# Selective-scan block over reordered tokens, followed by a gated expert layer

A Trainium2 kernel in raw Bass, and a series of changes to it. Each change is traced through the code, then its result is given.

Five engine programs run side by side: `sync` moves plain tensors, `pool` scatters and gathers token rows and sums parts of the scan, `act` evaluates functions, `pe` multiplies, and `dve` does the remaining elementwise work. After a setup that loads weights and builds masks, a first loop over the batch normalises, projects and convolves the tokens and scatters them as rows to `rows_d`. A second loop over `CHUNKS` runs the scan and stores to `y_d`, and a third loop over the batch gathers those rows and runs the expert layer. Order between engines comes from counting semaphores: a `Signal` turns a loop index and a step into the count to wait for, and `Steps` counts the vector engine's own instructions in the same way. Paired signals such as `b_full` and `b_free` hand a PSUM bank from the matrix engine to its reader and back.

## The inputs

The reference program's inputs, by name, type and shape:

~~~text
x: float32 [8, 256, 32, 32]
L0_conv_in_proj_w: float32 [768, 256]
L0_conv_in_proj_b: float32 [768]
L0_conv_dw_w: float32 [256, 1, 3]
L0_conv_dw_b: float32 [256]
L0_conv_dbc_w: float32 [34, 256]
L0_conv_dbc_b: float32 [34]
L0_conv_A_log: float32 [2, 8]
L0_conv_Dparam: float32 [2]
L0_conv_mobius: float32 [2, 4]
L0_conv_out_proj_w: float32 [256, 256]
L0_conv_out_proj_b: float32 [256]
L0_ffn_gate_w: float32 [256, 8]
L0_ffn_gate_b: float32 [8]
L0_ffn_expert_w: float32 [8, 256, 256]
L0_ffn_expert_b: float32 [8, 256]
~~~

## The kernel

This version passes the check below. Parts that the changes do not touch are left out, as marked.

~~~python
from contextlib import ExitStack
import concourse.bass as bass
from concourse import mybir
F32 = mybir.dt.float32
F32R = mybir.dt.float32r
I32 = mybir.dt.int32
U32 = mybir.dt.uint32
ALU = mybir.AluOpType
ACT = mybir.ActivationFunctionType
AX = mybir.AxisListType
P = 128
SUB = 64
BIG = 1e30
GATE_MIN = 0.1
class Signal:
    def __init__(self, sem, per):
        self.sem, self.per = sem, per
    def at(self, unit, k):
        return unit * self.per + k
class Steps:
    def __init__(self, engine, signal, unit):
        self.engine, self.signal, self.unit, self.k = engine, signal, unit, 0
    def did(self, instruction):
        instruction.then_inc(self.signal.sem, 1)
        self.k += 1
    def settle(self):
        self.engine.wait_ge(self.signal.sem, self.signal.at(self.unit, self.k))
    def end(self):
        assert self.k == self.signal.per, (self.k, self.signal.per)
def metaformer(nc, x, in_w, in_b, dw_w, dw_b, dbc_w, dbc_b, a_log, d_par, mobius, out_w, out_b,
               gate_w, gate_b, exp_w, exp_b, out):
    NB, C, H, W = x.shape
    N = H * W
    HEADS, S = a_log.shape
    E = gate_w.shape[1]
    KC = C // P
    NT = N // P
    MI = in_w.shape[0] // P
    GB = 4
    NG = NB // GB
    ST = HEADS * GB
    R = 1 + 2 * S
    RW = P + R
    HALF = N // 2
    TPH = HALF // P
    assert HEADS == KC == 2 and S == 8 and ST * SUB == 512 and P == 2 * S * ST and HALF == 512
    x_v = x.rearrange("b (k p) h w -> b p k (h w)", p=P)
    out_v = out.rearrange("b (k p) h w -> b p k (h w)", p=P)
    rows_d = nc.dram_tensor("rows_scratch", (NG * NT, ST, P, RW), F32).ap()
    y_d = nc.dram_tensor("y_scratch", (NG * NT, ST, P, P), F32).ap()
    rg_d = nc.dram_tensor("res_gate_scratch", (NB, P, 2 * KC * N), F32).ap()
    bc_d = nc.dram_tensor("bc_scratch", (2, S * ST, 6, P + SUB), F32).ap()
    with ExitStack() as ctx:
        def sb(name, shape, dt=F32):
            return ctx.enter_context(nc.sbuf_tensor(name, shape, dt))
        def sem(name):
            return ctx.enter_context(nc.semaphore(name))
        def signal(name, per):
            return Signal(sem(name), per)
        ctx.enter_context(nc.allow_non_contiguous_dma(reason="biases and small weights by channel"))
        win = [sb(f"win{v}", [P, KC, MI * P], F32R) for v in "hl"]
        wout = [sb(f"wout{v}", [P, KC, C], F32R) for v in "hl"]
        wexp = [sb(f"wexp{v}", [P, E * KC, C], F32R) for v in "hl"]
        wgate = [sb(f"wgate{v}", [P, KC, E], F32R) for v in "hl"]
        wdbc = sb("wdbc", [P, KC, HEADS * R])
        inb = sb("inb", [P, MI])
        dww = sb("dww", [P, KC, 3])
        dwb = sb("dwb", [P, KC])
        outb = sb("outb", [P, KC])
        dbcb = sb("dbcb", [P, HEADS, R])
        acol = sb("acol", [P, HEADS, S])
        abc = sb("abc", [P, S, ST])
        dpar = sb("dpar", [P, HEADS])
        gateb = sb("gateb", [P, E])
        expb = sb("expb", [E, C])
        dbcraw = sb("dbcraw", [HEADS * R, C])
# ... lines 77 to 128 left out
        bank = [ctx.enter_context(nc.psum_tensor(f"bank{i}", [P, 512], F32)) for i in range(8)]
        win_raw = xin[:, :, :].rearrange("p k n -> p (k n)")[:, 0:MI * C].rearrange("p (m c) -> p m c", c=C)
        wout_raw = xin[:, :, :].rearrange("p k n -> p (k n)")[:, MI * C:(MI + KC) * C].rearrange("p (m c) -> p m c", c=C)
        wexp_raw = ee[:, :, :].rearrange("p s n -> p (s n)").rearrange("p (j c) -> p j c", c=C)
        srow = [ysb[h][:, :, :].rearrange("p s n -> p (s n)") for h in range(HEADS)]
        junk = sm[:, :, :].rearrange("p s n -> p (s n)")
        cx = xf[:, 0, 0:12 * HEADS * NT].rearrange("p (q h t) -> p q h t", h=HEADS, t=NT)
        racc = xf[:, 1, 0:HEADS * NT * 4].rearrange("p (h t q) -> p h t q", h=HEADS, q=4)
        z = ssm[:, :, 0:HALF]
        tcm = ssm[:, :, HALF:2 * HALF]
        ttm = xf[:, 0, :].rearrange("p (t c) -> p t c", c=C)
        xn3 = xf[:, 1, :].rearrange("p (t c) -> p t c", c=C)
        zh, zl = (v[:, :, 0:HALF] for v in (xh, xl))
        x3h, x3l = (v[:, :, HALF:2 * HALF] for v in (xh, xl))
        osb = stage[:, :, :].rearrange("p t c -> p (t c)")[:, 0:KC * HALF].rearrange("p (k n) -> p k n", k=KC)
        small_in, win_in, wexp_in = sem("small_in"), sem("win_in"), sem("wexp_in")
        pool_setup = sem("pool_setup")
        parted = sem("parted")
        weights_t = sem("weights_t")
        scores_t = sem("scores_t")
        act_setup = sem("act_setup")
        dve_setup = Signal(sem("dve_setup"), 0)
        det_ready = sem("det_ready")
        score_ready = sem("score_ready")
        srow_ready = sem("srow_ready")
        setup_done = sem("setup_done")
        rank_done = sem("rank_done")
        pads_done = sem("pads_done")
        xin_ready = signal("xin_ready", 16)
        tb_full = [signal(f"tb_full{i}", 8) for i in range(2)]
        tb_free = [signal(f"tb_free{i}", 8) for i in range(2)]
        stats_done = signal("stats_done", 1)
        std_done = signal("std_done", 1)
        xn_ready = signal("xn_ready", NT)
        xh_ready = signal("xh_ready", 4)
        mm_full = [signal(f"mm_full{i}", MI) for i in range(2)]
        mm_used = [signal(f"mm_used{i}", MI) for i in range(2)]
        gate_ready = signal("gate_ready", 1)
        tap_ready = signal("tap_ready", KC)
        conv_ready = signal("conv_ready", KC)
        xf_ready = signal("xf_ready", KC)
        idx_ready = signal("idx_ready", 1)
        scattered = signal("scattered", 16 * HEADS * NT)
        rg_stored = signal("rg_stored", 16)
        dve1 = signal("dve1", 2 * NT + 2 + KC)
        xr_ready = [signal(f"xr_ready{i}", 16) for i in range(2)]
        dve2 = signal("dve2", 16)
        neg_ready = signal("neg_ready", 1)
        exp_neg = signal("exp_neg", 1)
        u_ready = signal("u_ready", 1)
        ln_u = signal("ln_u", 1)
        dt_ready = signal("dt_ready", 1)
        bt_ready = signal("bt_ready", 1)
        dtri_ready = signal("dtri_ready", 1)
        a_full = signal("a_full", 7)
        a_free = signal("a_free", 7)
        b_full = signal("b_full", 5)
        b_free = signal("b_free", 5)
        args_ready = signal("args_ready", 1)
        exp_args = signal("exp_args", 1)
        w_ready = signal("w_ready", 1)
        rows_hi = signal("rows_hi", 4)
        bc_stored = signal("bc_stored", 16)
        rl_ready = signal("rl_ready", 64)
        dist_ready = signal("dist_ready", 1)
        e_ready = signal("e_ready", S * HEADS)
        tree = signal("tree", 2)
        k_ready = signal("k_ready", 2)
        sy_full = [signal(f"sy_full{i}", 2) for i in range(2)]
        sy_free = [signal(f"sy_free{i}", 2) for i in range(2)]
        h_ready = signal("h_ready", 2)
        y_stored = [signal(f"y_stored{i}", 16) for i in range(2)]
        rg3_ready = signal("rg3_ready", 16)
        x3_ready = signal("x3_ready", 16)
        gathered = signal("gathered", 16 * HEADS * NT)
        idx3_ready = signal("idx3_ready", 2)
        t3_full = [signal(f"t3_full{i}", 5) for i in range(2)]
        t3_free = [signal(f"t3_free{i}", 5) for i in range(2)]
        m3_full = [signal(f"m3_full{i}", 10) for i in range(2)]
        m3_free = [signal(f"m3_free{i}", 10) for i in range(2)]
        z_ready = signal("z_ready", KC)
        zh_ready = signal("zh_ready", KC)
        zl_ready = signal("zl_ready", KC)
        t_ready = signal("t_ready", KC)
        stats3 = signal("stats3", 1)
        std3 = signal("std3", 1)
        xn3_ready = signal("xn3_ready", TPH)
        x3h_ready = signal("x3h_ready", KC)
        soft_in = signal("soft_in", 1)
        soft_exp = signal("soft_exp", 1)
        w3_ready = signal("w3_ready", 1)
        ffn_done = signal("ffn_done", 1)
        out_stored = signal("out_stored", 16)
        dve3 = signal("dve3", 2 * TPH + TPH * (E // 2) + 9)
        block = ctx.enter_context(nc.Block())
        CHUNKS = NG * NT
        A_BANK, B_BANK, SY_BANK = 4, 5, 6
        def bc(ap, axis, n):
            shape = list(ap.shape)
            shape.insert(axis, n)
            return ap.unsqueeze(axis).broadcast_to(shape)
        def part_waits(engine):
            engine.sem_inc(parted, 1)
        def split3(hi_lo_w, hi_lo_x):
            return ((hi_lo_w[0], hi_lo_x[0]), (hi_lo_w[0], hi_lo_x[1]), (hi_lo_w[1], hi_lo_x[0]))
        @block.sync
        def _(sync):
            sync.dma_start(win_raw, in_w.rearrange("(m p) c -> p m c", p=P)).then_inc(win_in, 16)
            sync.dma_start(wout_raw, out_w.rearrange("(m p) c -> p m c", p=P)).then_inc(win_in, 16)
            sync.dma_start(dbcraw[:, :], dbc_w).then_inc(win_in, 16)
            for dst, src in (
                (mob[:, :, :].rearrange("p h q -> p (h q)"), mobius.rearrange("h q -> (h q)").partition_broadcast(P)),
                (inb[:, :], in_b.rearrange("(m p) -> p m", p=P)),
                (dww[:, :, :], dw_w.rearrange("(k p) o t -> p k (o t)", p=P)),
                (dwb[:, :], dw_b.rearrange("(k p) -> p k", p=P)),
                (outb[:, :], out_b.rearrange("(k p) -> p k", p=P)),
                (dbcb[:, :, :].rearrange("p h r -> p (h r)"), dbc_b.partition_broadcast(P)),
                (acol[:, :, :].rearrange("p h s -> p (h s)"), a_log.rearrange("h s -> (h s)").partition_broadcast(P)),
                (dpar[:, :], d_par.partition_broadcast(P)),
                (gateb[:, :], gate_b.partition_broadcast(P)),
                (gateraw[:, :, :], gate_w.rearrange("(k p) e -> p k e", p=P)),
                (expb[:, :], exp_b),
            ):
                sync.dma_start(dst, src).then_inc(small_in, 16)
            sync.dma_start(wexp_raw, exp_w.rearrange("e (k p) d -> p (e k) d", p=P)).then_inc(wexp_in, 16)
            sync.wait_ge(weights_t, 6)
            with sync.Fori(0, NB) as b:
                sync.wait_ge(tb_full[1].sem, tb_full[1].at(b, 0))
                sync.dma_start(xin[:, :, :], x_v[b]).then_inc(xin_ready.sem, 16)
                sync.wait_ge(gate_ready.sem, gate_ready.at(b, 1))
                sync.dma_start(rg_d[b], rg[:, :, :].rearrange("p k n -> p (k n)")).then_inc(rg_stored.sem, 16)
            sync.wait_ge(scattered.sem, scattered.at(NB, 0))
            with sync.Fori(0, CHUNKS // 2) as u:
                for par in range(2):
                    q = 2 * u + par
                    sync.wait_ge(sy_free[1].sem, sy_free[1].at(q, 0))
                    sync.dma_start(xr[par][:, :, :], rows_d[q].rearrange("s r c -> r s c")).then_inc(
                        xr_ready[par].sem, 16)
                    sync.wait_ge(a_free.sem, a_free.at(q, 2))
                    sync.dma_start(bc_d[par], r6[:, :, :].bitcast(F32)).then_inc(bc_stored.sem, 16)
                    sync.wait_ge(bc_stored.sem, bc_stored.at(q, 16))
                    part_waits(sync)
                    sync.wait_ge(b_full.sem, b_full.at(q, 0))
                    for g in range(4):
                        sync.dma_start(rl[32 * g:32 * g + 6, :, :].bitcast(F32),
                                       bc_d[par, 16 * g:16 * g + 16].rearrange("q r c -> r q c")).then_inc(
                            rl_ready.sem, 16)
                    sync.wait_ge(sy_free[0].sem, sy_free[0].at(q, 2))
                    sync.wait_ge(sy_free[1].sem, sy_free[1].at(q, 2))
                    sync.dma_start(y_d[q].rearrange("s r c -> r s c"), ysb[par][:, :, :]).then_inc(
                        y_stored[par].sem, 16)
            sync.wait_ge(rg_stored.sem, rg_stored.at(NB, 0))
            with sync.Fori(0, NB) as b:
                sync.wait_ge(z_ready.sem, z_ready.at(2 * b, 0))
                sync.dma_start(rg[:, :, :].rearrange("p k n -> p (k n)"), rg_d[b]).then_inc(rg3_ready.sem, 16)
                sync.wait_ge(t_ready.sem, t_ready.at(2 * b, 0))
                sync.dma_start(xin[:, :, :], x_v[b]).then_inc(x3_ready.sem, 16)
                for hf in range(2):
                    for k in range(KC):
                        sync.wait_ge(t3_free[k].sem, t3_free[k].at(2 * b + hf, 5))
                    sync.dma_start(out_v[b, :, :, hf * HALF:(hf + 1) * HALF], osb).then_inc(out_stored.sem, 16)
            sync.wait_ge(out_stored.sem, out_stored.at(2 * NB, 0))
        @block.gpsimd
        def _(pool):
            pool.memset(ident[:, :], 0.0).then_inc(pool_setup, 1)
            for m in (cumu, cuml, before):
                pool.memset(m[:, :], 1.0).then_inc(pool_setup, 1)
            pool.memset(same[:, :], 0.0).then_inc(pool_setup, 1)
            pool.memset(bw[:, :, :], 0.0).then_inc(pool_setup, 1)
            pool.memset(cw[:, :, :], 0.0).then_inc(pool_setup, 1)
            pool.memset(kbd[:, :, :], 0.0).then_inc(pool_setup, 1)
            pool.memset(r6[:, :, :].bitcast(F32), 0.0).then_inc(pool_setup, 1)
            pool.iota(itok[:, :], [[P, NT]], base=0, channel_multiplier=1).then_inc(pool_setup, 1)
            pool.iota(itile[:, :], [[1, NT]], base=0, channel_multiplier=0).then_inc(pool_setup, 1)
            pool.wait_ge(pool_setup, 11)
            pool.affine_select(out=ident[:, :], in_=ident[:, :], compare_op=ALU.not_equal, fill=1.0, base=0,
                               pattern=[[-1, P]], channel_multiplier=1).then_inc(pool_setup, 1)
            pool.affine_select(out=cumu[:, :], in_=cumu[:, :], compare_op=ALU.is_ge, fill=0.0, base=0,
                               pattern=[[1, P]], channel_multiplier=-1).then_inc(pool_setup, 1)
            for m in (cuml, before):
                pool.affine_select(out=m[:, :], in_=m[:, :], compare_op=ALU.is_ge, fill=0.0, base=-1,
                                   pattern=[[-1, P]], channel_multiplier=1).then_inc(pool_setup, 1)
            pool.wait_ge(pool_setup, 15)
            pool.memset(same[0:SUB, 0:SUB], 1.0).then_inc(pool_setup, 1)
            pool.wait_ge(pool_setup, 16)
            pool.memset(same[SUB:P, SUB:P], 1.0).then_inc(pool_setup, 1)
            pool.wait_ge(pool_setup, 17)
            pool.affine_select(out=cumu[:, SUB:P], in_=cumu[:, SUB:P], compare_op=ALU.is_ge, fill=0.0,
                               base=-SUB, pattern=[[0, SUB]], channel_multiplier=1).then_inc(pool_setup, 1)
            pool.affine_select(out=cuml[:, 0:SUB], in_=cuml[:, 0:SUB], compare_op=ALU.is_ge, fill=0.0,
                               base=SUB - 1, pattern=[[0, SUB]], channel_multiplier=-1).then_inc(pool_setup, 1)
            pool.memset(ssm[:, :, 0:1], 0.0).then_inc(pads_done, 1)
            pool.memset(ssm[:, :, N + 1:N + 2], 0.0).then_inc(pads_done, 1)
            pool.wait_ge(small_in, 16 * 11)
            pool.wait_ge(rank_done, 1)
            pool.wait_ge(pads_done, 2)
            with pool.Fori(0, NB) as b:
                pool.wait_ge(tb_full[1].sem, tb_full[1].at(b, 0))
                for k in range(KC):
                    for hf in range(2):
                        pool.wait_ge(mm_used[hf].sem, mm_used[hf].at(b, k + 1))
                    part_waits(pool)
                    pool.tensor_scalar(xf[:, k, :], ssm[:, k, 1:N + 1], dww[:, k, 1:2], dwb[:, k:k + 1],
                                       ALU.mult, ALU.add).then_inc(tap_ready.sem, 1)
                pool.wait_ge(idx_ready.sem, idx_ready.at(b, 1))
                for t in range(NT):
                    pool.wait_ge(tb_free[t % 2].sem, tb_free[t % 2].at(b, 4 + t // 2 + 1))
                    part_waits(pool)
                    for h in range(HEADS):
                        pool.indirect_dma_start(
                            out=rows_d.rearrange("q s r c -> (q s r) c"),
                            out_offset=bass.IndirectOffsetOnAxis(ap=idxu[:, h, t:t + 1], axis=0),
                            in_=stage[:, t, h * RW:(h + 1) * RW], in_offset=None).then_inc(scattered.sem, 16)
            with pool.Fori(0, CHUNKS) as q:
                pool.wait_ge(k_ready.sem, k_ready.at(q, 0))
                pool.wait_ge(b_free.sem, b_free.at(q, 5))
                pool.tensor_tensor(ee[:, 0:4, :], ee[:, 0:4, :], ee[:, 4:8, :], ALU.add).then_inc(tree.sem, 1)
                pool.wait_ge(tree.sem, tree.at(q, 1))
                pool.tensor_tensor(ee[:, 0:2, :], ee[:, 0:2, :], ee[:, 2:4, :], ALU.add).then_inc(tree.sem, 1)
                pool.wait_ge(tree.sem, tree.at(q, 2))
                pool.wait_ge(sy_full[1].sem, sy_full[1].at(q, 0))
                for i in range(2):
                    r = slice(SUB * i, SUB * i + SUB)
                    if i:
                        pool.wait_ge(k_ready.sem, k_ready.at(q, 1))
                    pool.tensor_tensor(kbd[r, :, r], ee[r, 0, :].rearrange("p (s n) -> p s n", s=ST),
                                       ee[r, 1, :].rearrange("p (s n) -> p s n", s=ST),
                                       ALU.add).then_inc(k_ready.sem, 1)
            for par in range(2):
                pool.wait_ge(y_stored[par].sem, y_stored[par].at(CHUNKS // 2, 0))
            with pool.Fori(0, NB) as b:
                pool.wait_ge(z_ready.sem, z_ready.at(2 * b, 0))
                pool.wait_ge(idx3_ready.sem, idx3_ready.at(b, 1))
                part_waits(pool)
                for t in range(NT):
                    for h in range(HEADS):
                        pool.indirect_dma_start(
                            out=xtm[:, t, h * P:(h + 1) * P], out_offset=None,
                            in_=y_d.rearrange("q s r c -> (q s r) c"),
                            in_offset=bass.IndirectOffsetOnAxis(ap=idxu[:, h, t:t + 1], axis=0)).then_inc(
                            gathered.sem, 16)
        @block.scalar
        def _(act):
            act.wait_ge(small_in, 16 * 11)
            act.activation(acol[:, :, :], acol[:, :, :], ACT.Exp).then_inc(act_setup, 1)
            act.wait_ge(wexp_in, 16)
            act.activation(wexp[0][:, :, :], wexp_raw, ACT.Copy).then_inc(act_setup, 1)
            act.wait_ge(det_ready, 1)
            act.activation(cx[:, 11, :, 0], cx[:, 10, :, 0], ACT.Sqrt).then_inc(act_setup, 1)
            act.wait_ge(pads_done, 2)
            with act.Fori(0, NB) as b:
                for f in range(4):
                    act.wait_ge(tb_full[f % 2].sem, tb_full[f % 2].at(b, f // 2 + 1))
                    act.activation(xtm[:, 2 * f:2 * f + 2, :].rearrange("p t c -> p (t c)"), bank[f % 2][:, :],
                                   ACT.Copy).then_inc(tb_free[f % 2].sem, 1)
                act.wait_ge(stats_done.sem, stats_done.at(b, 1))
                act.activation(std[:, :], mv[:, :, 1], ACT.Sqrt).then_inc(std_done.sem, 1)
                for f in range(4):
                    hf, k = f // 2, f % 2
                    act.wait_ge(tb_full[k].sem, tb_full[k].at(b, 2 + hf + 1))
# ... lines 389 to 403 left out
                for k in range(KC):
                    act.wait_ge(conv_ready.sem, conv_ready.at(b, k + 1))
                    act.activation(xf[:, k, :], xf[:, k, :], ACT.Silu).then_inc(xf_ready.sem, 1)
                act.wait_ge(scattered.sem, scattered.at(b, 0))
                for t in range(NT):
                    act.wait_ge(tb_full[t % 2].sem, tb_full[t % 2].at(b, 4 + t // 2 + 1))
# ... lines 410 to 412 left out
            with act.Fori(0, CHUNKS) as q:
# ... lines 414 to 433 left out
                act.wait_ge(dist_ready.sem, dist_ready.at(q, 1))
                act.wait_ge(k_ready.sem, k_ready.at(q, 0))
                for s in range(S):
                    for h in range(HEADS):
# ... lines 438 to 441 left out
            with act.Fori(0, 2 * NB) as v:
# ... lines 443 to 445 left out
                for m in range(KC):
                    act.wait_ge(m3_full[m].sem, m3_full[m].at(v, 1))
                    act.activation(tcm[:, m, :], bank[2 + m][:, :], ACT.Silu,
                                   bias=outb[:, m:m + 1]).then_inc(m3_free[m].sem, 1)
                for f in range(2):
                    act.wait_ge(t3_full[f].sem, t3_full[f].at(v, 2))
# ... lines 452 to 467 left out
        def _(pe):
            pe.wait_ge(pool_setup, 19)
            pe.wait_ge(win_in, 48)
            for k in range(KC):
# ... lines 472 to 532 left out
                        for k in range(KC):
                            last = pe.matmul(bank[t % 2][:, h * RW + P:(h + 1) * RW], xf[:, k, toks],
                                             wdbc[:, k, h * R:(h + 1) * R], start=(k == 0), stop=(k == KC - 1))
                    last.then_inc(tb_full[t % 2].sem, 1)
            with pe.Fori(0, CHUNKS // 2) as u:
                for par in range(2):
                    q = 2 * u + par
                    pe.wait_ge(dt_ready.sem, dt_ready.at(q, 1))
                    pe.wait_ge(a_free.sem, a_free.at(q, 0))
                    pe.matmul(bank[A_BANK][:, 0:ST], cumu[:, :], dt[:, :], start=True, stop=True)
                    pe.matmul(bank[A_BANK][:, ST:2 * ST], cuml[:, :], dt[:, :], start=True, stop=True).then_inc(
                        a_full.sem, 1)
                    pe.wait_ge(dtri_ready.sem, dtri_ready.at(q, 1))
                    pe.wait_ge(b_free.sem, b_free.at(q, 0))
                    pe.matmul(bank[B_BANK][:, :], same[:, :], dtri[:, :, :].rearrange("p s n -> p (s n)"),
                              start=True, stop=True).then_inc(b_full.sem, 1)
                    pe.wait_ge(a_free.sem, a_free.at(q, 1))
                    part_waits(pe)
                    pe.transpose(bank[A_BANK][0:S * ST, 0:P], bt[:, :, :].rearrange("p s t -> p (s t)"), ident[:, :])
                    pe.transpose(bank[A_BANK][0:S * ST, P:2 * P], ct[:, :, :].rearrange("p s t -> p (s t)"),
                                 ident[:, :]).then_inc(a_full.sem, 1)
                    pe.wait_ge(w_ready.sem, w_ready.at(q, 1))
                    pe.wait_ge(a_free.sem, a_free.at(q, 2))
                    pe.transpose(bank[A_BANK][:, 0:P], cw[:, :, :].rearrange("p i c -> p (i c)"), ident[:, :])
                    for i in range(2):
                        end = SUB * (i + 1)
                        last = pe.matmul(bank[A_BANK][SUB * i:end, P:P + 1], args[:, 0, :], ident[:, end - 1:end],
                                         start=True, stop=True)
                    last.then_inc(a_full.sem, 1)
                    for h in range(HEADS):
                        pe.wait_ge(sy_free[h].sem, sy_free[h].at(q, 0))
                        pe.matmul(bank[SY_BANK + h][:, :], bw[:, :, :].rearrange("p i c -> p (i c)"),
                                  xr[par][:, h * GB:(h + 1) * GB, 0:P], start=True, stop=True).then_inc(
                            sy_full[h].sem, 1)
# ... lines 567 to 577 left out
                    pe.wait_ge(h_ready.sem, h_ready.at(q, 1))
                    pe.wait_ge(k_ready.sem, k_ready.at(q, 2))
                    for h in range(HEADS):
                        pe.wait_ge(sy_free[h].sem, sy_free[h].at(q, 1))
# ... lines 582 to 588 left out
            with pe.Fori(0, NB) as b:
                pe.wait_ge(gathered.sem, gathered.at(b + 1, 0))
                for hf in range(2):
                    v = 2 * b + hf
# ... lines 593 to 663 left out
        def _(dve):
            own = Steps(dve, dve_setup, 0)
            def tt(out, a, b, op):
                own.did(dve.tensor_tensor(out, a, b, op))
                own.settle()
            def ts(out, a, s1, s2, op0, op1=ALU.bypass):
                own.did(dve.tensor_scalar(out, a, s1, s2, op0, op1))
                own.settle()
            dve.wait_ge(weights_t, 6)
            jobs = [(wdbc[:, :, :], bank[5][:, 0:KC * P].rearrange("p (k c) -> p k c", c=P)[:, :, 0:HEADS * R])]
            for dst, src in jobs:
                own.did(dve.tensor_copy(dst, src))
            for k in range(KC):
                for w, src in ((win[0][:, k, 0:512], bank[2 * k][:, :]),
                               (win[0][:, k, 512:MI * P], bank[2 * k + 1][:, 0:MI * P - 512]),
                               (wout[0][:, k, :], bank[4][:, k * C:(k + 1) * C])):
                    own.did(dve.tensor_copy(w, src))
            dve.wait_ge(small_in, 16 * 11)
            own.did(dve.tensor_copy(wgate[0][:, :, :], gateraw[:, :, :]))
            own.settle()
            for k in range(KC):
                for w, hi, src in ((win[1][:, k, 0:512], win[0][:, k, 0:512], bank[2 * k][:, :]),
                                   (win[1][:, k, 512:MI * P], win[0][:, k, 512:MI * P],
                                    bank[2 * k + 1][:, 0:MI * P - 512]),
                                   (wout[1][:, k, :], wout[0][:, k, :], bank[4][:, k * C:(k + 1) * C])):
                    own.did(dve.tensor_tensor(w, src, hi.bitcast(F32), ALU.subtract))
            own.did(dve.tensor_tensor(wgate[1][:, :, :], gateraw[:, :, :], wgate[0][:, :, :].bitcast(F32),
                                      ALU.subtract))
            dve.wait_ge(act_setup, 2)
            own.did(dve.tensor_tensor(wexp[1][:, :, :], wexp_raw, wexp[0][:, :, :].bitcast(F32), ALU.subtract))
            dve.wait_ge(pool_setup, 19)
            ts(acol[:, :, :], acol[:, :, :], -1.0, None, ALU.mult)
            own.did(dve.tensor_copy(abc[:, :, :].rearrange("p s (h b) -> p s h b", h=HEADS),
                                    bc(acol[:, :, :].rearrange("p h s -> p s h"), 3, GB)))
# ... lines 698 to 723 left out
            tt(mob[:, :, :], mob[:, :, :], bc(T2[:, :, 0], 2, 4), ALU.mult)
            def coef(i):
                return bc(mob[:, :, i], 2, NT)
            tt(NR, X, coef(0), ALU.mult)
            tt(NR, NR, coef(1), ALU.add)
# ... lines 729 to 776 left out
            own.settle()
            ts(idxb[:, 1, :], idxb[:, 1, :], float(GB * P), None, ALU.add)
            own.did(dve.memset(hs[0][0:SUB, :], 0.0))
            own.settle()
            dve.tensor_copy(idxf[:, :, :], idxb[:, :, :]).then_inc(rank_done, 1)
            dve.wait_ge(rank_done, 1)
            dve.memset(softs[:, :, :], 0.0).then_inc(setup_done, 1)
            eps_ln = 1e-6
            for g in range(NG):
                with dve.Fori(g * GB, (g + 1) * GB) as b:
                    own = Steps(dve, dve1, b)
                    for t in range(NT):
                        if t % 2 == 0:
                            f = t // 2
                            dve.wait_ge(tb_free[f % 2].sem, tb_free[f % 2].at(b, f // 2 + 1))
                        own.did(dve.bn_stats(bst[:, t, :], xtm[:, t, :]))
                    own.settle()
                    part_waits(dve)
                    for t in range(NT):
                        own.did(dve.bn_aggr(mv[:, t, :], bst[:, t, :]))
                    own.settle()
                    dve.tensor_scalar(mv[:, :, 1], mv[:, :, 1], eps_ln, None, ALU.add).then_inc(stats_done.sem, 1)
                    dve.wait_ge(std_done.sem, std_done.at(b, 1))
                    own.did(dve.reciprocal(rstd[:, :], std[:, :]))
                    own.settle()
                    for t in range(NT):
                        dve.tensor_scalar(xtm[:, t, :], xtm[:, t, :], mv[:, t, 0:1], rstd[:, t:t + 1], ALU.subtract,
                                          ALU.mult).then_inc(xn_ready.sem, 1)
                    dve.wait_ge(scattered.sem, scattered.at(b, 0))
                    dve.tensor_copy(idxu[:, :, :], idxf[:, :, :]).then_inc(idx_ready.sem, 1)
                    dve.wait_ge(idx_ready.sem, idx_ready.at(b, 1))
                    own.did(dve.tensor_scalar(idxf[:, :, :], idxf[:, :, :], float(P), None, ALU.add))
                    for f in range(4):
                        hf, k = f // 2, f % 2
# ... lines 811 to 929 left out
            for g in range(NG):
                with dve.Fori(g * GB, (g + 1) * GB) as b:
                    dve.wait_ge(gathered.sem, gathered.at(b, 0))
                    dve.wait_ge(idx3_ready.sem, idx3_ready.at(b, 0))
                    dve.tensor_copy(idxu[:, :, :], idxf[:, :, :]).then_inc(idx3_ready.sem, 1)
# ... lines 935 to 938 left out
                    for hf in range(2):
# ... lines 940 to 945 left out
                                t3_free[k].sem, 1)
                            dve.wait_ge(t3_free[k].sem, t3_free[k].at(v, 1))
                            dve.tensor_tensor(z[:, k, :], z[:, k, :], rg[:, k, cols], ALU.add).then_inc(
                                z_ready.sem, 1)
                        for k in range(KC):
                            dve.wait_ge(zh_ready.sem, zh_ready.at(v, k + 1))
                            dve.tensor_tensor(zl[:, k, :], z[:, k, :], zh[:, k, :].bitcast(F32),
                                              ALU.subtract).then_inc(zl_ready.sem, 1)
                        dve.wait_ge(x3_ready.sem, x3_ready.at(b, 16))
                        for k in range(KC):
                            dve.wait_ge(m3_free[k].sem, m3_free[k].at(v, 1))
                            dve.tensor_tensor(tcm[:, k, :], tcm[:, k, :], xin[:, k, cols], ALU.add).then_inc(
                                t_ready.sem, 1)
                        for i in range(TPH):
                            dve.wait_ge(t3_free[i // 2].sem, t3_free[i // 2].at(v, 2))
                            own.did(dve.bn_stats(bst[:, i, :], ttm[:, i, :]))
                        own.settle()
                        part_waits(dve)
                        for i in range(TPH):
                            own.did(dve.bn_aggr(mv[:, i, :], bst[:, i, :]))
                        own.settle()
                        dve.tensor_scalar(mv[:, 0:TPH, 1], mv[:, 0:TPH, 1], eps_t, None, ALU.add).then_inc(
                            stats3.sem, 1)
                        dve.wait_ge(std3.sem, std3.at(v, 1))
                        own.did(dve.reciprocal(rstd[:, 0:TPH], std[:, 0:TPH]))
                        own.settle()
                        for i in range(TPH):
                            dve.tensor_scalar(xn3[:, i, :], ttm[:, i, :], mv[:, i, 0:1], rstd[:, i:i + 1],
                                              ALU.subtract, ALU.mult).then_inc(xn3_ready.sem, 1)
                        for k in range(KC):
                            dve.wait_ge(x3h_ready.sem, x3h_ready.at(v, k + 1))
                            dve.tensor_tensor(x3l[:, k, :], bank[k][:, :], x3h[:, k, :].bitcast(F32),
                                              ALU.subtract).then_inc(t3_free[k].sem, 1)
                        dve.wait_ge(m3_full[0].sem, m3_full[0].at(v, 2))
                        dve.tensor_tensor(soft[:, 0], bank[2][:, 0:TPH * E].rearrange("p (t e) -> p t e", e=E),
                                          bc(gateb[:, :], 1, TPH), ALU.add).then_inc(m3_free[0].sem, 1)
                        dve.wait_ge(m3_free[0].sem, m3_free[0].at(v, 2))
                        own.did(dve.tensor_reduce(softs[:, 0, :], soft[:, 0], AX.X, ALU.max))
# ... lines 984 to 1034 left out
_INS = ['x', 'L0_conv_in_proj_w', 'L0_conv_in_proj_b', 'L0_conv_dw_w', 'L0_conv_dw_b', 'L0_conv_dbc_w',
        'L0_conv_dbc_b', 'L0_conv_A_log', 'L0_conv_Dparam', 'L0_conv_mobius', 'L0_conv_out_proj_w',
        'L0_conv_out_proj_b', 'L0_ffn_gate_w', 'L0_ffn_gate_b', 'L0_ffn_expert_w', 'L0_ffn_expert_b']
def kernel(**inputs):
# ... lines 1039 to 1044 left out
    for name in _INS:
        a = _np.ascontiguousarray(inputs[name])
        arrays[f"in_{name}"] = a
        args.append(nc.dram_tensor(f"in_{name}", a.shape, _mybir.dt.from_np(a.dtype), kind="ExternalInput").ap())
    out = nc.dram_tensor("out_0", inputs["x"].shape, _mybir.dt.float32, kind="ExternalOutput").ap()
    metaformer(nc, *args, out)
    r = _run(nc, [arrays], core_ids=[0])
    return r.results[0]["out_0"]
~~~

## The check

Each version is built for the chip and then run in the instruction-level simulator with its race detector on. The run must end, and the outputs must be finite and agree with the reference within bounds. A version can fail by a data race (a PSUM bank conflict among them), a semaphore race, a deadlock, NaN or inf, wrong values, a read of memory that it has not written, or a refusal by the build. The simulator fills memory that was never written with NaN and refuses most reads of bytes that still belong to an earlier tile.

## Change 1, to the kernel above

~~~diff
--- before.py
+++ after.py
@@ -13,20 +13,20 @@
 BIG = 1e30
 GATE_MIN = 0.1
 class Signal:
-    def __init__(self, sem, per):
-        self.sem, self.per = sem, per
+    def __init__(self, sem, per, start):
+        self.sem, self.per, self.start = sem, per, start
     def at(self, unit, k):
-        return unit * self.per + k
+        return unit * self.per + k + self.start
 class Steps:
-    def __init__(self, engine, signal, unit):
-        self.engine, self.signal, self.unit, self.k = engine, signal, unit, 0
+    def __init__(self, engine, counts, unit):
+        self.engine, self.counts, self.unit, self.k = engine, counts, unit, 0
     def did(self, instruction):
-        instruction.then_inc(self.signal.sem, 1)
+        instruction.then_inc(self.counts.sem, 1)
         self.k += 1
     def settle(self):
-        self.engine.wait_ge(self.signal.sem, self.signal.at(self.unit, self.k))
+        self.engine.wait_ge(self.counts.sem, self.counts.at(self.unit, self.k))
     def end(self):
-        assert self.k == self.signal.per, (self.k, self.signal.per)
+        assert self.k == self.counts.per, (self.k, self.counts.per)
 def metaformer(nc, x, in_w, in_b, dw_w, dw_b, dbc_w, dbc_b, a_log, d_par, mobius, out_w, out_b,
                gate_w, gate_b, exp_w, exp_b, out):
     NB, C, H, W = x.shape
@@ -55,8 +55,11 @@
             return ctx.enter_context(nc.sbuf_tensor(name, shape, dt))
         def sem(name):
             return ctx.enter_context(nc.semaphore(name))
-        def signal(name, per):
-            return Signal(sem(name), per)
+        counted = []
+        SMALL = 9
+        def signal(name, per, start=1):
+            counted.append(Signal(sem(name), per, start))
+            return counted[-1]
         ctx.enter_context(nc.allow_non_contiguous_dma(reason="biases and small weights by channel"))
         win = [sb(f"win{v}", [P, KC, MI * P], F32R) for v in "hl"]
         wout = [sb(f"wout{v}", [P, KC, C], F32R) for v in "hl"]
@@ -147,7 +150,7 @@
         weights_t = sem("weights_t")
         scores_t = sem("scores_t")
         act_setup = sem("act_setup")
-        dve_setup = Signal(sem("dve_setup"), 0)
+        dve_setup = signal("dve_setup", 0)
         det_ready = sem("det_ready")
         score_ready = sem("score_ready")
         srow_ready = sem("srow_ready")
@@ -168,7 +171,7 @@
         conv_ready = signal("conv_ready", KC)
         xf_ready = signal("xf_ready", KC)
         idx_ready = signal("idx_ready", 1)
-        scattered = signal("scattered", 16 * HEADS * NT)
+        scattered = signal("scattered", 16 * HEADS * NT, start=16)
         rg_stored = signal("rg_stored", 16)
         dve1 = signal("dve1", 2 * NT + 2 + KC)
         xr_ready = [signal(f"xr_ready{i}", 16) for i in range(2)]
@@ -200,7 +203,7 @@
         y_stored = [signal(f"y_stored{i}", 16) for i in range(2)]
         rg3_ready = signal("rg3_ready", 16)
         x3_ready = signal("x3_ready", 16)
-        gathered = signal("gathered", 16 * HEADS * NT)
+        gathered = signal("gathered", 16 * HEADS * NT, start=16)
         idx3_ready = signal("idx3_ready", 2)
         t3_full = [signal(f"t3_full{i}", 5) for i in range(2)]
         t3_free = [signal(f"t3_free{i}", 5) for i in range(2)]
@@ -241,7 +244,6 @@
                 (inb[:, :], in_b.rearrange("(m p) -> p m", p=P)),
                 (dww[:, :, :], dw_w.rearrange("(k p) o t -> p k (o t)", p=P)),
                 (dwb[:, :], dw_b.rearrange("(k p) -> p k", p=P)),
-                (outb[:, :], out_b.rearrange("(k p) -> p k", p=P)),
                 (dbcb[:, :, :].rearrange("p h r -> p (h r)"), dbc_b.partition_broadcast(P)),
                 (acol[:, :, :].rearrange("p h s -> p (h s)"), a_log.rearrange("h s -> (h s)").partition_broadcast(P)),
                 (dpar[:, :], d_par.partition_broadcast(P)),
@@ -319,7 +321,7 @@
                                base=SUB - 1, pattern=[[0, SUB]], channel_multiplier=-1).then_inc(pool_setup, 1)
             pool.memset(ssm[:, :, 0:1], 0.0).then_inc(pads_done, 1)
             pool.memset(ssm[:, :, N + 1:N + 2], 0.0).then_inc(pads_done, 1)
-            pool.wait_ge(small_in, 16 * 11)
+            pool.wait_ge(small_in, 16 * SMALL)
             pool.wait_ge(rank_done, 1)
             pool.wait_ge(pads_done, 2)
             with pool.Fori(0, NB) as b:
@@ -369,7 +371,10 @@
                             gathered.sem, 16)
         @block.scalar
         def _(act):
-            act.wait_ge(small_in, 16 * 11)
+            for s in counted:
+                if s.start == 1:
+                    act.sem_inc(s.sem, 1)
+            act.wait_ge(small_in, 16 * SMALL)
             act.activation(acol[:, :, :], acol[:, :, :], ACT.Exp).then_inc(act_setup, 1)
             act.wait_ge(wexp_in, 16)
             act.activation(wexp[0][:, :, :], wexp_raw, ACT.Copy).then_inc(act_setup, 1)
@@ -678,7 +683,7 @@
                                (win[0][:, k, 512:MI * P], bank[2 * k + 1][:, 0:MI * P - 512]),
                                (wout[0][:, k, :], bank[4][:, k * C:(k + 1) * C])):
                     own.did(dve.tensor_copy(w, src))
-            dve.wait_ge(small_in, 16 * 11)
+            dve.wait_ge(small_in, 16 * SMALL)
             own.did(dve.tensor_copy(wgate[0][:, :, :], gateraw[:, :, :]))
             own.settle()
             for k in range(KC):
~~~

The change adds a `start` offset to every `Signal`, has `act` increment those starting at 1, drops the `outb` load and waits for `16 * SMALL` on `small_in`. Two things are to be checked: whether `16 * SMALL` on `small_in` means every load in the list has landed, and whether `scattered` and `gathered` receive the 16 that their `start` adds to each wait.

Without `outb` the list still holds ten loads, from `mob` to `expb`, and `gateb` is one of them. Ten times 16 is 160, while `16 * SMALL` is 144. Nine finished loads satisfy the wait with the tenth still in flight. The Trainium skill's page "DMA: Bandwidth & Descriptors" says that completion is not FIFO per issuing engine, so the missing one need not be the last. `act` meets this wait right after its increments, and its next instruction takes `Exp` of `acol`, which may be the load that is missing. The count can be met by different sets of loads, which is a semaphore race.

`scattered` and `gathered` have `start=16`, but the loop in `act` serves only `s.start == 1`. At `b` = 0 `dve` waits for `scattered.at(0, 0)` = 16 before it raises `idx_ready`, and `pool` scatters only after `idx_ready`, so these two would lock each other. `outb`, the bias of a later `Silu`, has also lost its load. Both faults lie behind the setup, so the wait on `small_in` is met first.

Verdict: it fails with a semaphore race.

Result: the version failed with a semaphore race.

~~~text
SemaphoreRace: Activation (I-541) waits for semaphore $100 small_in >= 144, which can be met by SP (I-55) (incremented it to 16), SP (I-56) (incremented it to 32), SP (I-57) (incremented it to 48), SP (I-58) (incremented it to 64), SP (I-59) (incremented it to 80), SP (I-60) (incremented it to 96), SP (I-61) (incremented it to 112), SP (I-62) (incremented it to 128), SP (I-63) (incremented it to 144) and also by SP (I-56) (incremented it to 32), SP (I-57) (incremented it to 48), SP (I-58) (incremented it to 64), SP (I-59) (incremented it to 80), SP (I-60) (incremented it to 96), SP (I-61) (incremented it to 112), SP (I-62) (incremented it to 128), SP (I-63) (incremented it to 144), SP (I-64) (incremented it to 160): on hardware the wait may pass after either.
~~~

## Change 2, to the kernel above

~~~diff
--- before.py
+++ after.py
@@ -143,7 +143,6 @@
         osb = stage[:, :, :].rearrange("p t c -> p (t c)")[:, 0:KC * HALF].rearrange("p (k n) -> p k n", k=KC)
         small_in, win_in, wexp_in = sem("small_in"), sem("win_in"), sem("wexp_in")
         pool_setup = sem("pool_setup")
-        parted = sem("parted")
         weights_t = sem("weights_t")
         scores_t = sem("scores_t")
         act_setup = sem("act_setup")
@@ -228,7 +227,7 @@
             shape.insert(axis, n)
             return ap.unsqueeze(axis).broadcast_to(shape)
         def part_waits(engine):
-            engine.sem_inc(parted, 1)
+            engine.wait_ge(pool_setup, 1)
         def split3(hi_lo_w, hi_lo_x):
             return ((hi_lo_w[0], hi_lo_x[0]), (hi_lo_w[0], hi_lo_x[1]), (hi_lo_w[1], hi_lo_x[0]))
         @block.sync
@@ -325,22 +324,21 @@
             with pool.Fori(0, NB) as b:
                 pool.wait_ge(tb_full[1].sem, tb_full[1].at(b, 0))
                 for k in range(KC):
+                    part_waits(pool)
                     for hf in range(2):
                         pool.wait_ge(mm_used[hf].sem, mm_used[hf].at(b, k + 1))
-                    part_waits(pool)
                     pool.tensor_scalar(xf[:, k, :], ssm[:, k, 1:N + 1], dww[:, k, 1:2], dwb[:, k:k + 1],
                                        ALU.mult, ALU.add).then_inc(tap_ready.sem, 1)
                 pool.wait_ge(idx_ready.sem, idx_ready.at(b, 1))
                 for t in range(NT):
+                    part_waits(pool)
                     pool.wait_ge(tb_free[t % 2].sem, tb_free[t % 2].at(b, 4 + t // 2 + 1))
-                    part_waits(pool)
                     for h in range(HEADS):
                         pool.indirect_dma_start(
                             out=rows_d.rearrange("q s r c -> (q s r) c"),
                             out_offset=bass.IndirectOffsetOnAxis(ap=idxu[:, h, t:t + 1], axis=0),
                             in_=stage[:, t, h * RW:(h + 1) * RW], in_offset=None).then_inc(scattered.sem, 16)
             with pool.Fori(0, CHUNKS) as q:
-                pool.wait_ge(k_ready.sem, k_ready.at(q, 0))
                 pool.wait_ge(b_free.sem, b_free.at(q, 5))
                 pool.tensor_tensor(ee[:, 0:4, :], ee[:, 0:4, :], ee[:, 4:8, :], ALU.add).then_inc(tree.sem, 1)
                 pool.wait_ge(tree.sem, tree.at(q, 1))
@@ -349,8 +347,6 @@
                 pool.wait_ge(sy_full[1].sem, sy_full[1].at(q, 0))
                 for i in range(2):
                     r = slice(SUB * i, SUB * i + SUB)
-                    if i:
-                        pool.wait_ge(k_ready.sem, k_ready.at(q, 1))
                     pool.tensor_tensor(kbd[r, :, r], ee[r, 0, :].rearrange("p (s n) -> p s n", s=ST),
                                        ee[r, 1, :].rearrange("p (s n) -> p s n", s=ST),
                                        ALU.add).then_inc(k_ready.sem, 1)
@@ -358,8 +354,8 @@
                 pool.wait_ge(y_stored[par].sem, y_stored[par].at(CHUNKS // 2, 0))
             with pool.Fori(0, NB) as b:
                 pool.wait_ge(z_ready.sem, z_ready.at(2 * b, 0))
+                part_waits(pool)
                 pool.wait_ge(idx3_ready.sem, idx3_ready.at(b, 1))
-                part_waits(pool)
                 for t in range(NT):
                     for h in range(HEADS):
                         pool.indirect_dma_start(
@@ -546,8 +542,8 @@
                     pe.wait_ge(b_free.sem, b_free.at(q, 0))
                     pe.matmul(bank[B_BANK][:, :], same[:, :], dtri[:, :, :].rearrange("p s n -> p (s n)"),
                               start=True, stop=True).then_inc(b_full.sem, 1)
+                    part_waits(pe)
                     pe.wait_ge(a_free.sem, a_free.at(q, 1))
-                    part_waits(pe)
                     pe.transpose(bank[A_BANK][0:S * ST, 0:P], bt[:, :, :].rearrange("p s t -> p (s t)"), ident[:, :])
                     pe.transpose(bank[A_BANK][0:S * ST, P:2 * P], ct[:, :, :].rearrange("p s t -> p (s t)"),
                                  ident[:, :]).then_inc(a_full.sem, 1)
@@ -790,8 +786,8 @@
                             f = t // 2
                             dve.wait_ge(tb_free[f % 2].sem, tb_free[f % 2].at(b, f // 2 + 1))
                         own.did(dve.bn_stats(bst[:, t, :], xtm[:, t, :]))
+                    part_waits(dve)
                     own.settle()
-                    part_waits(dve)
                     for t in range(NT):
                         own.did(dve.bn_aggr(mv[:, t, :], bst[:, t, :]))
                     own.settle()
@@ -959,8 +955,8 @@
                         for i in range(TPH):
                             dve.wait_ge(t3_free[i // 2].sem, t3_free[i // 2].at(v, 2))
                             own.did(dve.bn_stats(bst[:, i, :], ttm[:, i, :]))
-                        own.settle()
                         part_waits(dve)
+                        own.settle()
                         for i in range(TPH):
                             own.did(dve.bn_aggr(mv[:, i, :], bst[:, i, :]))
                         own.settle()
~~~

The change drops `parted`, makes `part_waits` a wait on `pool_setup`, moves most of its calls one step earlier, and removes the pool engine's two waits on `k_ready`. Two things are to be checked: whether every instruction after a `part_waits` call is still held by all its waits, and whether the remaining waits order the adds on `ee` and `kbd` across chunks.

`pool_setup` is raised 19 times by `pool`, and its first memset adds to it without waiting. The new `part_waits` asks for 1, so it always passes. Where a call moved, the waits it crossed still stand before the instruction: both `mm_used` waits before `tensor_scalar`, `tb_free` before the scatters, `idx3_ready` before the gathers, `a_free` before the transposes, `own.settle()` before `bn_aggr`. Counts only rise, so the order among waits is immaterial and each of these instructions keeps all of its waits.

`b_free.at(q, 5)` is 5q + 5, the same number as `b_free.at(q + 1, 0)`, for which `pe` waits before overwriting `bank[B_BANK]`. It therefore stands for chunk q's fills having been read. `pe` passed `k_ready.at(q - 1, 2)` = 2q earlier in its program, and the Trainium skill's page "TensorE: Matmul & The Clock Gate" says matmuls start in program order. Both earlier adds into `kbd`, which read `ee`, are thus complete before `ee` is rewritten.

Within a chunk the two adds use partitions 0–63 and 64–127. The kept `sy_full[1]` wait, at 2q, still precedes them.

Verdict: it passes the check.

Result: the version passed the check.

## Change 3, to the kernel above

~~~diff
--- before.py
+++ after.py
@@ -13,20 +13,20 @@
 BIG = 1e30
 GATE_MIN = 0.1
 class Signal:
-    def __init__(self, sem, per):
-        self.sem, self.per = sem, per
+    def __init__(self, sem, per, start):
+        self.sem, self.per, self.start = sem, per, start
     def at(self, unit, k):
-        return unit * self.per + k
+        return unit * self.per + k + self.start
 class Steps:
-    def __init__(self, engine, signal, unit):
-        self.engine, self.signal, self.unit, self.k = engine, signal, unit, 0
+    def __init__(self, engine, counts, unit):
+        self.engine, self.counts, self.unit, self.k = engine, counts, unit, 0
     def did(self, instruction):
-        instruction.then_inc(self.signal.sem, 1)
+        instruction.then_inc(self.counts.sem, 1)
         self.k += 1
     def settle(self):
-        self.engine.wait_ge(self.signal.sem, self.signal.at(self.unit, self.k))
+        self.engine.wait_ge(self.counts.sem, self.counts.at(self.unit, self.k))
     def end(self):
-        assert self.k == self.signal.per, (self.k, self.signal.per)
+        assert self.k == self.counts.per, (self.k, self.counts.per)
 def metaformer(nc, x, in_w, in_b, dw_w, dw_b, dbc_w, dbc_b, a_log, d_par, mobius, out_w, out_b,
                gate_w, gate_b, exp_w, exp_b, out):
     NB, C, H, W = x.shape
@@ -55,8 +55,11 @@
             return ctx.enter_context(nc.sbuf_tensor(name, shape, dt))
         def sem(name):
             return ctx.enter_context(nc.semaphore(name))
-        def signal(name, per):
-            return Signal(sem(name), per)
+        counted = []
+        SMALL = 9
+        def signal(name, per, start=1):
+            counted.append(Signal(sem(name), per, start))
+            return counted[-1]
         ctx.enter_context(nc.allow_non_contiguous_dma(reason="biases and small weights by channel"))
         win = [sb(f"win{v}", [P, KC, MI * P], F32R) for v in "hl"]
         wout = [sb(f"wout{v}", [P, KC, C], F32R) for v in "hl"]
@@ -147,7 +150,7 @@
         weights_t = sem("weights_t")
         scores_t = sem("scores_t")
         act_setup = sem("act_setup")
-        dve_setup = Signal(sem("dve_setup"), 0)
+        dve_setup = signal("dve_setup", 0)
         det_ready = sem("det_ready")
         score_ready = sem("score_ready")
         srow_ready = sem("srow_ready")
@@ -168,7 +171,7 @@
         conv_ready = signal("conv_ready", KC)
         xf_ready = signal("xf_ready", KC)
         idx_ready = signal("idx_ready", 1)
-        scattered = signal("scattered", 16 * HEADS * NT)
+        scattered = signal("scattered", 16 * HEADS * NT, start=16)
         rg_stored = signal("rg_stored", 16)
         dve1 = signal("dve1", 2 * NT + 2 + KC)
         xr_ready = [signal(f"xr_ready{i}", 16) for i in range(2)]
@@ -200,7 +203,7 @@
         y_stored = [signal(f"y_stored{i}", 16) for i in range(2)]
         rg3_ready = signal("rg3_ready", 16)
         x3_ready = signal("x3_ready", 16)
-        gathered = signal("gathered", 16 * HEADS * NT)
+        gathered = signal("gathered", 16 * HEADS * NT, start=16)
         idx3_ready = signal("idx3_ready", 2)
         t3_full = [signal(f"t3_full{i}", 5) for i in range(2)]
         t3_free = [signal(f"t3_free{i}", 5) for i in range(2)]
@@ -241,11 +244,9 @@
                 (inb[:, :], in_b.rearrange("(m p) -> p m", p=P)),
                 (dww[:, :, :], dw_w.rearrange("(k p) o t -> p k (o t)", p=P)),
                 (dwb[:, :], dw_b.rearrange("(k p) -> p k", p=P)),
-                (outb[:, :], out_b.rearrange("(k p) -> p k", p=P)),
                 (dbcb[:, :, :].rearrange("p h r -> p (h r)"), dbc_b.partition_broadcast(P)),
                 (acol[:, :, :].rearrange("p h s -> p (h s)"), a_log.rearrange("h s -> (h s)").partition_broadcast(P)),
                 (dpar[:, :], d_par.partition_broadcast(P)),
-                (gateb[:, :], gate_b.partition_broadcast(P)),
                 (gateraw[:, :, :], gate_w.rearrange("(k p) e -> p k e", p=P)),
                 (expb[:, :], exp_b),
             ):
@@ -290,6 +291,8 @@
             sync.wait_ge(out_stored.sem, out_stored.at(2 * NB, 0))
         @block.gpsimd
         def _(pool):
+            pool.dma_start(outb[:, :], out_b.rearrange("(k p) -> p k", p=P)).then_inc(scattered.sem, 16)
+            pool.dma_start(gateb[:, :], gate_b.partition_broadcast(P)).then_inc(gathered.sem, 16)
             pool.memset(ident[:, :], 0.0).then_inc(pool_setup, 1)
             for m in (cumu, cuml, before):
                 pool.memset(m[:, :], 1.0).then_inc(pool_setup, 1)
@@ -319,7 +322,7 @@
                                base=SUB - 1, pattern=[[0, SUB]], channel_multiplier=-1).then_inc(pool_setup, 1)
             pool.memset(ssm[:, :, 0:1], 0.0).then_inc(pads_done, 1)
             pool.memset(ssm[:, :, N + 1:N + 2], 0.0).then_inc(pads_done, 1)
-            pool.wait_ge(small_in, 16 * 11)
+            pool.wait_ge(small_in, 16 * SMALL)
             pool.wait_ge(rank_done, 1)
             pool.wait_ge(pads_done, 2)
             with pool.Fori(0, NB) as b:
@@ -369,7 +372,10 @@
                             gathered.sem, 16)
         @block.scalar
         def _(act):
-            act.wait_ge(small_in, 16 * 11)
+            for s in counted:
+                if s.start == 1:
+                    act.sem_inc(s.sem, 1)
+            act.wait_ge(small_in, 16 * SMALL)
             act.activation(acol[:, :, :], acol[:, :, :], ACT.Exp).then_inc(act_setup, 1)
             act.wait_ge(wexp_in, 16)
             act.activation(wexp[0][:, :, :], wexp_raw, ACT.Copy).then_inc(act_setup, 1)
@@ -678,7 +684,7 @@
                                (win[0][:, k, 512:MI * P], bank[2 * k + 1][:, 0:MI * P - 512]),
                                (wout[0][:, k, :], bank[4][:, k * C:(k + 1) * C])):
                     own.did(dve.tensor_copy(w, src))
-            dve.wait_ge(small_in, 16 * 11)
+            dve.wait_ge(small_in, 16 * SMALL)
             own.did(dve.tensor_copy(wgate[0][:, :, :], gateraw[:, :, :]))
             own.settle()
             for k in range(KC):
~~~

The change offsets every `Signal` by `start`, with `act` incrementing those starting at 1, and moves the `outb` and `gateb` loads to the pool queue, counted on `scattered` and `gathered`. Two things are to be checked: whether each offset wait still passes only after the instructions it counts, and whether `outb` and `gateb` have landed, behind a wait, before each is read.

`at` now gives `unit * self.per + k + self.start`. `act` adds 1 to each signal with `start` 1 ahead of its first wait, so those increments depend on nothing. A wait for V + 1 still needs a count of V from the counted instructions with that 1 present, and more without it. For `scattered`, `per` is 16 · 2 · 8 = 256, so `scattered.at(b, 0)` is 256b + 16. `dve` passes it before raising `idx_ready`, and batch b's scatters follow `idx_ready`, so exactly 16b + 1 DMAs are issued and all must land. `idx3_ready` does the same for `gathered`. The list on `small_in` holds nine loads, and 9 · 16 is `16 * SMALL`.

The first 16 on `scattered` come from the `outb` load, since scatters start only after `dve` has seen them. `act` waits for `scattered.at(0, 0)` in its batch loop, well before `bias=outb[:, m:m + 1]`. The first 16 on `gathered` come from the `gateb` load: `dve` waits for them before raising `idx3_ready`, which the gathers need, and reads `gateb` only afterwards. Both tensors have landed when read.

Verdict: it passes the check.

Result: the version passed the check.

## Change 4, on top of change 3

~~~diff
--- before.py
+++ after.py
@@ -343,7 +343,6 @@
                             out_offset=bass.IndirectOffsetOnAxis(ap=idxu[:, h, t:t + 1], axis=0),
                             in_=stage[:, t, h * RW:(h + 1) * RW], in_offset=None).then_inc(scattered.sem, 16)
             with pool.Fori(0, CHUNKS) as q:
-                pool.wait_ge(k_ready.sem, k_ready.at(q, 0))
                 pool.wait_ge(b_free.sem, b_free.at(q, 5))
                 pool.tensor_tensor(ee[:, 0:4, :], ee[:, 0:4, :], ee[:, 4:8, :], ALU.add).then_inc(tree.sem, 1)
                 pool.wait_ge(tree.sem, tree.at(q, 1))
@@ -352,8 +351,6 @@
                 pool.wait_ge(sy_full[1].sem, sy_full[1].at(q, 0))
                 for i in range(2):
                     r = slice(SUB * i, SUB * i + SUB)
-                    if i:
-                        pool.wait_ge(k_ready.sem, k_ready.at(q, 1))
                     pool.tensor_tensor(kbd[r, :, r], ee[r, 0, :].rearrange("p (s n) -> p s n", s=ST),
                                        ee[r, 1, :].rearrange("p (s n) -> p s n", s=ST),
                                        ALU.add).then_inc(k_ready.sem, 1)
~~~

The change removes the pool engine's two waits on `k_ready`, one at the start of each chunk and one between the two adds into `kbd`. Two things are to be checked: whether the wait on `b_free` orders the first add on `ee` after the previous chunk's reads of it, and whether `k_ready.at(q, 2)` still means that both adds into `kbd` are complete.

The first add of a chunk rewrites `ee[:, 0:4, :]`, and the preceding chunk's adds into `kbd` read `ee[r, 0, :]` and `ee[r, 1, :]`. The Trainium skill's "GPSIMD Engine Reference" says consecutive Pool instructions are no barrier between cores, so the order is traced through a semaphore. `b_free.at(q, 5)` is 5q + 6, equal to `b_free.at(q + 1, 0)`, the count at which `pe` may overwrite `bank[B_BANK]`. It stands for chunk q's fills having been made and read. `pe` makes them after passing `k_ready.at(q - 1, 2)` = 2q + 1 in its own program. That count is the 1 from `act` plus two adds for each of q chunks, so the earlier reads are complete.

The two adds into `kbd` cover partitions 0–63 and 64–127, in `ee` and in `kbd` alike, so neither touches the other's bytes. Each adds 1 to `k_ready` on completion. `pe` waits for `k_ready.at(q, 2)` = 2q + 3, which needs both in either order. The next chunk's adds cannot supply the count, because they stand behind `b_free`, which needs `pe` to have passed this wait.

Verdict: it passes the check.

Result: the version passed the check.
